# A change to a kernel

A Trainium2 kernel in raw Bass. Each change is traced through the code before it is run; then its result is given, and at the end why.

## The kernel

This version passes the check below. Parts that the changes do not touch are left out, as marked.

~~~python
from contextlib import ExitStack
import numpy as np
import concourse.bass as bass
from concourse import mybir
F32 = mybir.dt.float32
BF16 = mybir.dt.bfloat16
I32 = mybir.dt.int32
U32 = mybir.dt.uint32
ALU = mybir.AluOpType
ACT = mybir.ActivationFunctionType
AX = mybir.AxisListType
ds = bass.ds
P = 128
N = 3125
D = 256
NB = -(-N // P)
# ... lines 17 to 20 left out
ET = 4
EG = ET * P
NG = (E + NB * (EG - 1)) // EG
UN = 4
# ... lines 25 to 30 left out
F = 1024
FC = F // P
KC = D // P
NE = 8
CAP = max(1, -(-5 * N // (4 * NE)))
# ... lines 36 to 42 left out
TW = D + H
# ... lines 44 to 67 left out
QC = QR + QM
# ... lines 69 to 71 left out
RING = 12
QP = 32
ST = 3 * QP
# ... lines 75 to 109 left out
    def sb(name, shape, dt=F32):
        return ctx.enter_context(nc.sbuf_tensor(stage + name, shape, dt))
# ... lines 112 to 120 left out
    def sem(name):
        sems.append(nc.alloc_semaphore(stage + name))
        return sems[-1]
# ... lines 124 to 143 left out
        self.nc, self.C, self.A, self.p = nc, C, A, p
# ... lines 145 to 222 left out
        to = below[:, b:b + 1] if b else below[:, NB:NB + 1]
# ... lines 224 to 231 left out
        sb, ps, sem = alloc(nc, ctx, "sort_")
# ... lines 233 to 238 left out
        to = [sb(f"to{k}", [P, 1], I32) for k in range(2)]
# ... lines 240 to 325 left out
def stage_encode_count(nc, C, A):
    with ExitStack() as ctx:
        sb, ps, sem = alloc(nc, ctx, "encode_")
# ... lines 329 to 578 left out
        sb, ps, sem = alloc(nc, ctx, "mix_")
        one = sb("one", [P, 1])
        xn = [sb(f"xn{k}", [P, D]) for k in range(2)]
        oh = [sb(f"ohl{k}", [P, ST]) for k in range(2)]
        xT = [sb(f"xT{k}", [P, KC * P]) for k in range(2)]
# ... lines 584 to 831 left out
        sb, ps, sem = alloc(nc, ctx, f"scores{layer}_")
# ... lines 833 to 902 left out
        sb, ps, sem = alloc(nc, ctx, f"dense{layer}_")
# ... lines 904 to 1002 left out
def stage_attend(nc, C, A, table, layer):
    with ExitStack() as ctx:
        sb, ps, sem = alloc(nc, ctx, f"attend{layer}_")
        ix = [sb(f"ix{k}", [P, ET, 2], I32) for k in range(UN)]
        G = [sb(f"G{k}", [P, ET, TW]) for k in range(UN)]
# ... lines 1008 to 1031 left out
        with nc.Block(no_gpsimd_drain=True) as block:
# ... lines 1033 to 1148 left out
            def _(act):
                with when_near(C, act, 0):
                    def front(g, k):
# ... lines 1152 to 1154 left out
                        nc.scalar.activation(pen[k % 2][:, :], p_oT[:, :], ACT.Copy, bias=-1.0).then_inc(s_cp, 1)
# ... lines 1156 to 1220 left out
def stage_between(nc, C, A):
    with ExitStack() as ctx:
        sb, ps, sem = alloc(nc, ctx, "between_")
# ... lines 1224 to 1229 left out
        s_w = sem("s_w"); s_wa = sem("s_wa"); s_wac = sem("s_wac"); s_den = sem("s_den"); s_h = sem("s_h")
        s_t = sem("s_t"); s_tc = sem("s_tc"); s_f = sem("s_f"); s_row = sem("s_row")
        s_rowd = sem("s_rowd")
        feat = C.feat[:, :].rearrange("p (b h d) -> p b h d", h=H, d=HW)
        with nc.Block(no_gpsimd_drain=True) as block:
            @block.sync
            def _(sp):
# ... lines 1237 to 1239 left out
                sp.dma_start(cols[:, :], A["b1"].rearrange("(c p) -> p c", p=P), allow_slow_non_contiguous=True).then_inc(s_w, 16)
# ... lines 1241 to 1245 left out
            def _(v):
# ... lines 1247 to 1251 left out
                def divide(b):
# ... lines 1253 to 1255 left out
                    nc.vector.tensor_tensor(h1[b % 3][:, :].rearrange("p (h d) -> p h d", h=H), a,
                                            den[:, b * H:(b + 1) * H].unsqueeze(2).broadcast_to([P, H, HD]), ALU.mult).then_inc(s_h, 1)
# ... lines 1258 to 1269 left out
            def _(act):
                act.wait_ge(s_w, 64)
                for b in range(NB):
# ... lines 1273 to 1275 left out
                    for c in range(KC):
                        nc.scalar.activation(hT[b % 2][:, c * P:c * P + P], p_t[b % 2][:, c * P:c * P + P], ACT.Relu, bias=cols[:, c:c + 1]).then_inc(s_tc, 1)
            @block.tensor
            def _(pe):
                def turn(b):
                    pe.wait_ge(s_h, b + 1)
                    if b >= 2:
                        pe.wait_ge(s_tc, (b - 1) * KC)
# ... lines 1284 to 1291 left out
                for b in range(NB):
                    pe.wait_ge(s_tc, (b + 1) * KC)
# ... lines 1294 to 1300 left out
def stage_route(nc, C, A):
    with ExitStack() as ctx:
        sb, ps, sem = alloc(nc, ctx, "route_")
        bias = sb("bias2", [P, D]); den = sb("den2", [P, NB * H])
# ... lines 1305 to 1308 left out
        xT = [sb(f"xTr{k}", [P, KC * P]) for k in range(2)]
        lg = sb("lg", [P, NB, NE]); top = sb("top", [P, NB]); cand = sb("cand", [P, NB, NE]); ahead = sb("ahead", [P, NE])
        ixf = sb("ixf", [P, NB]); ex = sb("ex", [P, NB, NE]); sm = sb("sm", [P, NB])
        one = sb("one", [P, NB, NE]); up = sb("up", [P, P]); onesq = sb("onesq2", [P, P])
# ... lines 1313 to 1319 left out
        s_xa = sem("s_xa"); s_t = sem("s_t"); s_tc = sem("s_tc"); s_l = sem("s_l"); s_lc = sem("s_lc"); s_one = sem("s_one"); s_cs = sem("s_cs")
        s_ex0 = sem("s_ex0"); s_ex1 = sem("s_ex1"); s_lane = sem("s_lane"); s_mark = sem("s_mark"); s_in = sem("s_in"); s_tab = sem("s_tab"); s_out = sem("s_out"); s_xad = sem("s_xad"); s_nil = sem("s_nil")
        s_fill = sem("s_fill"); s_next = sem("s_next")
        with nc.Block(no_gpsimd_drain=True) as block:
            @block.sync
            def _(sp):
                sp.dma_start(bias[:, :], A["b2"].partition_broadcast(P)).then_inc(s_w, 16)
# ... lines 1327 to 1336 left out
                for e in range(2):
                    sp.dma_start(C.ew2[e][:, :, :], A["ew2"][e * F:(e + 1) * F, :].rearrange("(c p) f -> p c f", p=P)).then_inc(s_next, 16)
# ... lines 1339 to 1357 left out
            def _(v):
# ... lines 1359 to 1375 left out
                def shifted(b):
                    v.wait_ge(s_e1, b + 1)
                    nc.vector.tensor_tensor(t1[b % 2][:, :], t1[b % 2][:, :], bias[:, :], ALU.add).then_inc(s_e2, 1)
# ... lines 1379 to 1414 left out
                v.wait_ge(s_l, NB)
# ... lines 1416 to 1418 left out
                nc.vector.tensor_reduce(top[:, :], lg[:, :, :], AX.X, ALU.max).then_inc(s_top, 1)
                nc.vector.tensor_scalar(ahead[:, :], C.iota[:, 0:NE], float(-NE), None, ALU.add).then_inc(s_top, 1)
                v.wait_ge(s_top, 2)
                nc.vector.tensor_tensor(ex[:, :, :], lg[:, :, :], top[:, :].unsqueeze(2).broadcast_to([P, NB, NE]), ALU.subtract).then_inc(s_ex0, 1)
                nc.vector.tensor_tensor(cand[:, :, :], lg[:, :, :], top[:, :].unsqueeze(2).broadcast_to([P, NB, NE]), ALU.is_equal).then_inc(s_top, 1)
# ... lines 1424 to 1433 left out
                nc.vector.tensor_tensor(one[:, :, :], one[:, :, :], val[:, :].unsqueeze(2).broadcast_to([P, NB, NE]), ALU.mult).then_inc(s_one, 1)
# ... lines 1435 to 1448 left out
                nc.vector.tensor_tensor(pos3[:, :, :], pos3[:, :, :], one[:, :, :], ALU.mult).then_inc(s_v, 1)
# ... lines 1450 to 1484 left out
            def _(act):
                for b in range(NB + 1):
# ... lines 1487 to 1489 left out
                    if b >= 1:
                        act.wait_ge(s_t, b)
                        if b >= 3:
                            act.wait_ge(s_l, b - 2)
                        nc.scalar.copy(xT[(b - 1) % 2][:, :], p_t[(b - 1) % 2][:, 0:KC * P]).then_inc(s_tc, 1)
# ... lines 1495 to 1497 left out
            def _(pe):
                pe.wait_ge(s_w, 48)
                def turn(b):
                    pe.wait_ge(s_xa, b + 1)
                    if b >= 2:
                        pe.wait_ge(s_tc, b - 1)
# ... lines 1504 to 1507 left out
                for b in range(NB):
                    if b + 1 < NB:
                        turn(b + 1)
                    pe.wait_ge(s_tc, b + 1)
                    for kc in range(KC):
                        t = nc.tensor.matmul(p_l[:, b * NE:b * NE + NE], xT[b % 2][:, kc * P:kc * P + P], gw[:, kc, :], start=(kc == 0), stop=(kc == KC - 1))
                    t.then_inc(s_l, 1)
# ... lines 1515 to 1530 left out
def stage_experts(nc, C, A):
    with ExitStack() as ctx:
        sb, ps, sem = alloc(nc, ctx, "experts_")
        TS = TF + 1; wide = [P] * TF + [LEFT]
        w1, w2, b1, b2, dst = C.ew1, C.ew2, C.eb1, C.eb2, C.edst
        xi = C.exi
        xT = sb("xTe", [P, KC, CAP]); hT = sb("hTe", [P, FC, CAP])
# ... lines 1538 to 1541 left out
        s_t = sem("s_t"); s_tc = sem("s_tc"); s_h = sem("s_h"); s_hc = sem("s_hc")
# ... lines 1543 to 1559 left out
        with nc.Block(no_gpsimd_drain=True) as block:
            @block.sync
            def _(sp):
# ... lines 1563 to 1567 left out
                for e in range(NE):
                    k = e % 2
                    if e + 2 < NE:
                        sp.wait_ge(s_h, (e + 1) * FC)
# ... lines 1572 to 1575 left out
                    if e + 2 < NE:
                        sp.wait_ge(s_y, (e + 1) * TS)
                        sp.dma_start(w2[k][:, :, :], A["ew2"][(e + 2) * F:(e + 3) * F, :].rearrange("(c p) f -> p c f", p=P)).then_inc(s_w2[k], 16)
# ... lines 1579 to 1608 left out
            def _(v):
                nc.vector.memset(onesq[:, :], 1.0).then_inc(s_q, 1)
                def boundaries():
                    nc.vector.tensor_scalar(qi[:, :], dst[:, :], QP.bit_length() - 1, None, ALU.arith_shift_right).then_inc(s_b, 1)
# ... lines 1613 to 1701 left out
                def shared(p, bias, share, out, w):
                    done, n = tiles[0] + 1, 6 * tiles[0]
                    tiles[0] += 1
                    nc.vector.tensor_tensor(y[0:w, :], p, bias, ALU.add).then_inc(s_yc, 1)
# ... lines 1706 to 1737 left out
            def _(act):
                for e in range(NE):
                    act.wait_ge(s_t, e + 1)
                    nc.scalar.copy(xT[:, :, :], p_t[:, :, 0:CAP]).then_inc(s_tc, 1)
                    for c in range(FC):
                        act.wait_ge(s_h, e * FC + c + 1)
                        nc.scalar.activation(hT[:, c, :], p_h[:, c % 2, 0:CAP], ACT.Relu, bias=b1[:, e, c:c + 1]).then_inc(s_hc, 1)
            @block.tensor
            def _(pe):
                def turn(e):
                    k = e % 2
                    pe.wait_ge(s_x[k], 16 * TS * (e // 2 + 1))
                    if e >= 1:
                        pe.wait_ge(s_tc, e)
# ... lines 1752 to 1756 left out
                def hidden(e):
                    k = e % 2
                    pe.wait_ge(s_tc, e + 1)
                    if e >= 2:
                        pe.wait_ge(s_w1[k], 16 * (e // 2))
                    for c in range(FC):
                        n = e * FC + c
                        if n >= 2:
                            pe.wait_ge(s_hc, n - 1)
                        for kc in range(KC):
                            m = nc.tensor.matmul(p_h[:, c % 2, 0:CAP], w1[k][:, kc, c * P:c * P + P], xT[:, kc, :], start=(kc == 0), stop=(kc == KC - 1))
                        m.then_inc(s_h, 1)
                        if n == FC - 2:
                            pe.wait_ge(s_q, 2)
                            pe.wait_ge(s_b, QK + 6)
                            nc.tensor.matmul(p_q[:, 0:QN + 2], onesq[:, :], below[:, :], start=True, stop=True).then_inc(s_tot, 1)
# ... lines 1773 to 1790 left out
def stage_gated_in(nc, C, A):
    with ExitStack() as ctx:
        sb, ps, sem = alloc(nc, ctx, "gated_in_")
# ... lines 1794 to 1797 left out
        xn = [sb(f"xng{k}", [P, D]) for k in range(2)]; xT = [sb(f"xTg{k}", [P, KC * P]) for k in range(2)]
# ... lines 1799 to 1805 left out
        s_one = sem("s_one"); s_xn = sem("s_xn"); s_t = sem("s_t"); s_tc = sem("s_tc"); s_a = sem("s_a"); s_row = sem("s_row"); s_x = sem("s_x")
# ... lines 1807 to 1809 left out
        with nc.Block(no_gpsimd_drain=True) as block:
# ... lines 1811 to 1839 left out
            def _(gp):
# ... lines 1841 to 1855 left out
                for b in range(NB + late):
                    if b == late - 2:
# ... lines 1858 to 1864 left out
                        nc.gpsimd.tensor_copy(b3S[QP:QP + 1, :], b3[:, :]).then_inc(s_bs, 1)
# ... lines 1866 to 1868 left out
                        nc.gpsimd.tensor_copy(b3S[2 * QP:2 * QP + 1, :], b3[:, :]).then_inc(s_bs, 1)
# ... lines 1870 to 1874 left out
            def _(v):
# ... lines 1876 to 1893 left out
                def residual(b, k):
                    v.wait_ge(s_xn, b + 1)
                    x = C.X[:, b * D:(b + 1) * D]
                    nc.vector.tensor_tensor(x, x, xn[k][:, :], ALU.add).then_inc(s_x, 1)
# ... lines 1898 to 1920 left out
            def _(act):
# ... lines 1922 to 1929 left out
                def normal(b, k):
# ... lines 1931 to 1934 left out
                    nc.scalar.activation(xn[k][:, :], C.X[:, b * D:(b + 1) * D], ACT.Identity, bias=off[:, b:b + 1], scale=rstd[:, b:b + 1]).then_inc(s_xn, 1)
                def back(b, k):
# ... lines 1937 to 1939 left out
                    nc.scalar.copy(xT[k][:, :], p_t[k][:, 0:KC * P]).then_inc(s_tc, 1)
# ... lines 1941 to 1959 left out
            def _(pe):
# ... lines 1961 to 1968 left out
                def turn(b, k):
                    pe.wait_ge(s_xn, b + 1)
                    if b >= 2:
                        pe.wait_ge(s_tc, b - 1)
                    for c in range(KC):
                        t = nc.tensor.transpose(p_t[k][:, c * P:c * P + P], xn[k][:, c * P:c * P + P], C.ident[:, :])
                    t.then_inc(s_t, 1)
                def products(b, k):
                    pe.wait_ge(s_tc, b + 1)
# ... lines 1978 to 1980 left out
                    for a, lo, w in ((0, 0, D), (1, D, 2 * D)):
                        for kc in range(KC):
                            nc.tensor.matmul(p_a[k][:, a, 0:w], xT[k][:, kc * P:kc * P + P], w3[:, kc, lo:lo + w], start=(kc == 0), stop=False)
# ... lines 1984 to 1991 left out
def stage_strips(nc, C, A):
    with ExitStack() as ctx:
        sb, ps, sem = alloc(nc, ctx, "strips_")
        G = [C.Wd[:, k * FC * D:(k + 1) * FC * D].rearrange("p (h d) -> p h d", h=H) for k in range(NE)] + [sb(f"G{k}", [P, H, 2 * D]) for k in range(NE, RING)]
        row = [sb(f"row{k}", [ST, H, P], BF16) for k in range(RR)]; ipt = sb("ipt", [ST, P]); ip = sb("ip", [ST, 1])
        oh = [sb(f"oh{k}", [P, H, QP]) for k in range(4)]; nil = sb("nil", [P, 2 * D], BF16)
        ohT = [sb(f"ohT{k}", [ST, H * P], BF16) for k in range(2)]
        tv = [sb(f"tv{k}", [P, H, D]) for k in range(2)]; wrs = [sb(f"wrs{k}", [ST, H, D], BF16) for k in range(3)]
        sv = [sb(f"sv{k}", [P, H, 2 * D]) for k in range(2)]
        total = sb("total", [P, 2 * D]); h = total[:, 0:D]; den = total[:, D:2 * D]; U = [sb(f"U{k}", [P, D]) for k in range(2)]
# ... lines 2002 to 2008 stand in the diff
        Gs = sb("Gs", [P, 1, 2 * D]); s_gs = sem("s_gs")
        s_row = [sem(f"s_row{k}") for k in range(RR)]; s_ip = sem("s_ip"); s_wr = [sem(f"s_wr{k}") for k in range(3)]; s_oT = sem("s_oT"); s_nil = sem("s_nil"); s_oh = sem("s_oh"); s_b = sem("s_b"); s_t = sem("s_t")
# ... lines 2011 to 2022 stand in the diff
        def wide(g):
            return H if g % QC < QR else 1
        def slot(g):
            b, i = divmod(g, QC)
            return b * BS + min(i, QR)
# ... lines 2028 to 2036 left out
        def rows(g):
            return G[slot(g) % RING][:, 0:wide(g), :] if g % QC <= QR else Gs[:, :, :]
        def each_step(group, tail):
# ... lines 2040 to 2042 left out
                for back in (3, 2, 1):
                    if b >= back:
                        tail(b - back, i + (back - 1) * QC)
            last, one, two = NB - 1, QC, 2 * QC
            for b, i in ((last, 0), (last - 2, two), (last, 1), (last - 2, two + 1), (last - 1, one + 2), (last, 2), (last - 1, one + 3), (last, 3),
# ... lines 2048 to 2055 stand in the diff
            def _(sp):
                with when_even(C, sp, 1):
                    def load_row(g):
                        if g >= RR:
                            sp.wait_ge(s_oT, g - RR + 1)
                        sp.dma_start(row[g % RR][:, :, :].rearrange("p j e -> p (j e)"),
                                     C.dlr_d[g * H:(g + 1) * H, :].rearrange("j e -> (j e)").partition_broadcast(ST)).then_inc(s_row[g % RR], 16)
                    def load_wr(b):
                        for s in range(3):
                            sp.dma_start(wrs[b % 3][s * QP:(s + 1) * QP, :, :],
                                         C.wr_d[s, b * P:(b + 1) * P, :].rearrange("(j p) d -> p j d", p=QP)).then_inc(s_wr[b % 3], 16)
# ... lines 2067 to 2077 left out
                    sp.dma_start(b1[:, :], A["fb1"].rearrange("(c p) -> p c", p=P), allow_slow_non_contiguous=True).then_inc(s_w, 16)
# ... lines 2079 to 2082 left out
                    for g in range(RR, (NB + 3) * QC + 3):
# ... lines 2084 to 2093 left out
                        for e in range(NE):
                            if last_of(e) + 8 == g:
                                sp.wait_ge(s_use, last_of(e) + 1)
                                sp.dma_start(C.Wd[:, e * FC * D:(e + 1) * FC * D].rearrange("p (c d) -> p c d", d=D),
                                             A["fWd"][e * F:(e + 1) * F, :].rearrange("(c p) d -> p c d", p=P)).then_inc(s_Wd, 16)
                        b, i = divmod(g - 22, QC)
# ... lines 2100 to 2110 stand in the diff
                with when_even(C, gp, 1):
                    for g in range(NG4):
                        b, i = divmod(g, QC)
                        n = slot(g)
                        if n >= RING and i <= QR:
                            gp.wait_ge(s_use, last_user(n - RING) + 1)
                        for j in range(strips(g)):
                            index = C.ixq[:, b * H + j, i, 0:1] if i < QR else C.mixed[:, b, 0:1]
                            gp.indirect_dma_start(out=G[n % RING][:, j, :], out_offset=None, in_=C.tab3[:, :],
# ... lines 2120 to 2124 left out
            def _(v):
                with when_even(C, v, 1):
                    def masks(g):
# ... lines 2128 to 2134 left out
                        nc.vector.tensor_tensor(oh[g % 4][:, :, :], C.iota[:, 0:QP].unsqueeze(1).broadcast_to([P, H, QP]),
                                                C.dlq[:, b * H:(b + 1) * H, i:i + 1].broadcast_to([P, H, QP]), ALU.is_equal).then_inc(s_oh, 1)
                    nc.vector.tensor_tensor(ipt[:, :], C.ident[0:ST, :], C.iota[0:ST, :], ALU.mult).then_inc(s_ip, 1)
# ... lines 2138 to 2140 left out
                    for s in range(1, 3):
                        nc.vector.tensor_scalar(ip[s * QP:(s + 1) * QP, :], ip[s * QP:(s + 1) * QP, :], float(-s * QP), None, ALU.add).then_inc(s_ip, 1)
                    v.wait_ge(s_ip, 4)
                    def add(g):
# ... lines 2145 to 2148 left out
                        nc.vector.tensor_tensor(tv[g % 2][:, 0:wide(g), :], rows(g)[:, :, 0:D], p_b[:, 0:wide(g), :], ALU.add).then_inc(s_t, 1)
# ... lines 2150 to 2158 left out
                    def tail(b, i):
# ... lines 2160 to 2174 left out
                        if i == 3:
                            if b == 0:
                                v.wait_ge(s_w, 96)
                                v.wait_ge(s_wg, 2)
                                nc.vector.tensor_copy(wgp[:, :, 0:NE], wgt[:, :, :]).then_inc(s_wg, 1)
# ... lines 2180 to 2194 left out
                        if i == QC + 3:
# ... lines 2196 to 2198 left out
                            if b >= 2:
                                v.wait_ge(s_t2, b - 1)
                            nc.vector.tensor_scalar(xn[b % 2][:, :], x, mv2[:, 0:1], rstd2[:, 0:1], ALU.subtract, ALU.mult).then_inc(s_xn, 1)
                        if i == 2 * QC + 3:
                            v.wait_ge(s_l, b + 1)
                            nc.vector.tensor_tensor(C.lg[:, b, :], ffn(b)[:, 512:512 + NE], bg[:, :], ALU.add).then_inc(s_lg, 1)
# ... lines 2205 to 2207 left out
                    nc.vector.memset(wgp[:, :, :], 0.0).then_inc(s_wg, 1)
                    nc.vector.tensor_reduce(sel[:, :], C.ident[:, :].rearrange("p (s e) -> p e s", e=QP)[:, 0:NE, :], AX.X, ALU.add).then_inc(s_wg, 1)
# ... lines 2210 to 2212 left out
            def _(act):
                with when_even(C, act, 1):
                    def group(g):
# ... lines 2216 to 2218 left out
                        nc.scalar.activation(p_s[:, 0:wide(g), :], tv[g % 2][:, 0:wide(g), :], ACT.Sigmoid).then_inc(s_s2, 1)
                        if g >= 2:
                            act.wait_ge(s_sg, g - 1)
                        nc.scalar.activation(sv[g % 2][:, 0:wide(g), D:2 * D], tv[g % 2][:, 0:wide(g), :], ACT.Sigmoid).then_inc(s_s, 1)
                    def tail(b, i):
                        if i == 0:
# ... lines 2225 to 2228 left out
                            nc.scalar.activation(total[:, D:2 * D], p_sg[b % 2][:, D:2 * D], ACT.Copy, bias=1e-6).then_inc(s_tot, 1)
# ... lines 2230 to 2235 left out
                        if i == QC + 4:
                            act.wait_ge(s_t2, b + 1)
                            if b >= 1:
                                act.wait_ge(s_h, FC * b)
                            nc.scalar.copy(xT[:, :], ffn(b)[:, 0:KC * P]).then_inc(s_tc, 1)
# ... lines 2241 to 2252 stand in the diff
                                act.wait_ge(s_l, b)
# ... lines 2254 to 2261 stand in the diff
                            nc.scalar.copy(rowed(b)[:, 512:F], ffn(b)[:, 512:F]).then_inc(s_hr, 1)
                    each_step(group, tail)
            @block.tensor
            def _(pe):
                with when_even(C, pe, 1):
# ... lines 2267 to 2277 left out
                    def sums(g):
# ... lines 2279 to 2284 left out
                        for j in range(H):
                            t = nc.tensor.matmul(p_sg[b % 2][j * QP:(j + 1) * QP, :], oh[g % 4][:, j, :], sv[g % 2][:, j % wide(g), :],
                                                 start=(i == 0), stop=(i == QC - 1), tile_position=(0, j * QP))
# ... lines 2288 to 2297 left out
                    def tail(b, i):
                        if i == QC + 4:
# ... lines 2300 to 2302 left out
                            elif b >= 1:
                                pe.wait_ge(s_hr, 2 * b - 1)
                            for c in range(KC):
                                t = nc.tensor.transpose(ffn(b)[:, c * P:c * P + P], xn[b % 2][:, c * P:c * P + P], C.ident[:, :])
                            t.then_inc(s_t2, 1)
                        if QC + 5 <= i < QC + 8:
                            if i == QC + 5:
                                if b == 0:
                                    pe.wait_ge(s_w, 96)
                                pe.wait_ge(s_tc, b + 1)
                            if i == QC + 6 and 1 <= b < NB - 1:
                                pe.wait_ge(s_hr, 2 * b)
                            for q in range(3 * (i - QC - 5), min(3 * (i - QC - 4), FC)):
                                for kc in range(KC):
                                    t = nc.tensor.matmul(ffn(b)[:, q * P:q * P + P], w1[:, kc, q * P:q * P + P], xT[:, kc * P:kc * P + P], start=(kc == 0), stop=(kc == KC - 1))
                                t.then_inc(s_h, 1)
                        if i == 2 * QC:
                            if b == 0:
                                pe.wait_ge(s_wg, 3)
                            pe.wait_ge(s_he, FC * b + FC)
# ... lines 2323 to 2341 stand in the diff
                    each_step(group, tail)
def stage_gated(nc, C, A):
    with ExitStack() as ctx:
        sb, ps, sem = alloc(nc, ctx, "gated_")
        C.acc3 = C.Wd[:, 0:NB * 2 * D]; C.wr3 = sb("wr3", [P, NB * 3 * D], BF16)
        C.ix = sb("ixall", [P, NG * ET, 2], I32); C.dl = sb("dlall", [P, NG * ET])
        s_wr = sem("s_wr"); s_ix = sem("s_ix"); s_dl = sem("s_dl"); s_store = sem("s_store")
        G = [sb(f"G{k}", [P, ET, 2 * D]) for k in range(UN - 1)] + [C.Wd[:, NB * 2 * D:NB * 2 * D + ET * 2 * D].rearrange("p (c d) -> p c d", d=2 * D)]
# ... lines 2350 to 2352 left out
        tv = sb("tv", [P, ET, D])
# ... lines 2354 to 2359 left out
        tables = Tables(nc, C, A, sb, sem, p_sg[0], [G[k][:, :, :].rearrange("p c d -> p (c d)") for k in range(3)])
# ... lines 2361 to 2372 left out
        with nc.Block(no_gpsimd_drain=True) as block:
# ... lines 2374 to 2388 left out
            def _(gp):
                with when_even(C, gp, 0):
                    tables.gpsimd()
                    gp.wait_ge(s_ix, 16 * NG)
                    for g in range(NG):
                        if g >= UN:
                            gp.wait_ge(s_use, g - UN + 1)
                        for j in range(ET):
                            gp.indirect_dma_start(out=G[g % UN][:, j, :], out_offset=None, in_=C.tab3[:, :],
                                                  in_offset=bass.IndirectOffsetOnAxis(ap=C.ix[:, g * ET + j, 0:1], axis=0)).then_inc(s_g[g % UN], 16)
            @block.vector
            def _(v):
                with when_even(C, v, 0):
# ... lines 2402 to 2420 left out
                    def step(g, k):
# ... lines 2422 to 2424 left out
                        nc.vector.tensor_tensor(tv[:, :, :], G[k][:, :, 0:D], p_b[k % 2][:, :, :], ALU.add).then_inc(s_t, 1)
# ... lines 2426 to 2428 left out
                        nc.vector.tensor_tensor(sv[k % 2][:, :, 0:D], G[k][:, :, D:2 * D], sv[k % 2][:, :, D:2 * D], ALU.mult).then_inc(s_use, 1)
# ... lines 2430 to 2436 left out
            def _(act):
                with when_even(C, act, 0):
# ... lines 2439 to 2444 left out
                    def step(g, k):
                        act.wait_ge(s_t, g + 1)
                        from_step(2, act, s_sg, g, g - 1)
                        nc.scalar.activation(sv[k % 2][:, :, D:2 * D], tv[:, :, :], ACT.Sigmoid).then_inc(s_s, 1)
# ... lines 2449 to 2489 left out
def hidden_loops(nc, w1, b1, xT, HT, p_t, p_h, s_t, s_tc, s_h, s_hc, s_used):
    def matmuls(pe, b, k):
        pe.wait_ge(s_tc, b + 1)
        for a in range(2):
            from_step(2, pe, s_hc, b, b * 2 - 3 + a)
            for c in range(4):
                q = a * 4 + c
                for kc in range(KC):
                    t = nc.tensor.matmul(p_h[k % 2][:, a, c * P:c * P + P], w1[:, kc, q * P:q * P + P], xT[k % 2][:, kc * P:kc * P + P],
                                         start=(kc == 0), stop=(kc == KC - 1))
            t.then_inc(s_h, 1)
    def copy_x(act, b, k):
        act.wait_ge(s_t, b + 1)
        from_step(2, act, s_h, b, b * 2 - 2)
        nc.scalar.copy(xT[k % 2][:, :], p_t[k % 2][:, 0:KC * P]).then_inc(s_tc, 1)
    def gelu(act, b, k):
        from_step(2, act, s_used, b, b - 1)
        for a in range(2):
            act.wait_ge(s_h, b * 2 + a + 1)
            for c in range(4):
                q = a * 4 + c
                t = nc.scalar.activation(HT[k % 2][:, q * P:q * P + P], p_h[k % 2][:, a, c * P:c * P + P], ACT.Gelu, bias=b1[:, q:q + 1])
            t.then_inc(s_hc, 1)
    return matmuls, copy_x, gelu
def stage_gate(nc, C, A):
    with ExitStack() as ctx:
        sb, ps, sem = alloc(nc, ctx, "gate_")
# ... lines 2517 to 2525 left out
        xT = [sb(f"xT{k}", [P, KC * P]) for k in range(2)]
        HT = [sb(f"HT{k}", [P, FC * P]) for k in range(2)]
        w1 = sb("w1", [P, KC, F]); b1 = sb("b1", [P, FC]); wgt = sb("wg", [P, FC, NE]); bg = sb("bg", [P, NE])
        gam = sb("gam", [P, D]); bet = sb("bet", [P, D]); xf = sb("xf", [P, NB * D])
        p_t = [ps(f"p_t{k}", [P, 512]) for k in range(2)]; p_h = [ps(f"p_h{k}", [P, 2, 512]) for k in range(2)]; p_l = ps("p_l", [P, 512]); p_r = ps("p_r", [P, 512])
        hrow = sb("hrow", [P, F]); s_tr = sem("s_tr"); s_hr = sem("s_hr"); s_hd = sem("s_hd"); s_xd = sem("s_xd"); s_Wd = sem("s_Wd")
        s_xn = sem("s_xn"); s_t = sem("s_t"); s_tc = sem("s_tc"); s_h = sem("s_h"); s_hc = sem("s_hc"); s_l = sem("s_l"); s_lc = sem("s_lc")
        s_wd = sem("s_wd")
        matmuls, copy_x, gelu = hidden_loops(nc, w1, b1, xT, HT, p_t, p_h, s_t, s_tc, s_h, s_hc, s_l)
        with nc.Block(no_gpsimd_drain=True) as block:
            @block.sync
            def _(sp):
                with when_even(C, sp, 0):
# ... lines 2539 to 2546 left out
                    sp.dma_start(b1[:, :], A["fb1"].rearrange("(c p) -> p c", p=P), allow_slow_non_contiguous=True).then_inc(s_wd, 16)
                    sp.dma_start(wgt[:, :, :], A["fWg"].rearrange("(c p) e -> p c e", p=P)).then_inc(s_wd, 16)
                    sp.dma_start(bg[:, :], A["fbg"].partition_broadcast(P)).then_inc(s_wd, 16)
                    for b in range(4, NB):
                        sp.wait_ge(s_ur, b - 3)
                        load_u(b)
                    for e in range(NE):
# ... lines 2554 to 2559 stand in the diff
                    for b in range(NB):
                        gp.wait_ge(s_hr, 2 * b + 2)
                        gp.dma_start(C.hx_d[b * P:(b + 1) * P, 0:F], hrow[:, :]).then_inc(s_hd, 16)
                    gp.wait_ge(s_q, NB * 5)
                    gp.dma_start(C.hx_d[:, F:F + D].rearrange("(b p) d -> p b d", p=P), C.X[:, :].rearrange("p (b d) -> p b d", d=D)).then_inc(s_xd, 16)
                    gp.wait_ge(s_hd, 16 * NB)
                    gp.wait_ge(s_xd, 16)
            @block.vector
            def _(v):
                with when_even(C, v, 0):
# ... lines 2570 to 2627 left out
                    v.wait_ge(s_l, NB)
# ... lines 2629 to 2631 left out
            def _(act):
                with when_even(C, act, 0):
# ... lines 2634 to 2641 left out
                    def rows(b):
                        for a in range(2):
                            act.wait_ge(s_tr, 2 * b + a + 1)
                            if a == 0 and b >= 1:
                                act.wait_ge(s_hd, 16 * b)
                            nc.scalar.copy(hrow[:, a * 512:(a + 1) * 512], p_r[:, :]).then_inc(s_hr, 1)
# ... lines 2648 to 2665 left out
            def _(pe):
                with when_even(C, pe, 0):
                    pe.wait_ge(s_wd, 64)
                    def front(b, k):
                        pe.wait_ge(s_xn, b + 1)
                        from_step(2, pe, s_tc, b, b - 1)
                        for c in range(KC):
                            t = nc.tensor.transpose(p_t[k][:, c * P:c * P + P], xf[:, b * D + c * P:b * D + c * P + P], C.ident[:, :])
                        t.then_inc(s_t, 1)
                    def gate(b, k):
                        pe.wait_ge(s_hc, b * 2 + 2)
                        for q in range(FC):
                            t = nc.tensor.matmul(p_l[:, b * NE:b * NE + NE], HT[k][:, q * P:q * P + P], wgt[:, q, :], start=(q == 0), stop=(q == FC - 1))
                        t.then_inc(s_l, 1)
                        for a in range(2):
                            if 2 * b + a >= 1:
                                pe.wait_ge(s_hr, 2 * b + a)
                            for c in range(4):
                                q = a * 4 + c
                                t = nc.tensor.transpose(p_r[:, c * P:c * P + P], HT[k][:, q * P:q * P + P], C.ident[:, :])
# ... lines 2686 to 2696 left out
def stage_dense(nc, C, A, out):
    with ExitStack() as ctx:
        sb, ps, sem = alloc(nc, ctx, "dense_")
        Wd = C.Wd; lg = C.lg
# ... lines 2701 to 2703 left out
        one = sb("one", [P, NB, NE]); tot = sb("tot", [P, NB, NE]); run = sb("run", [P, NE, NB]); pos3 = sb("pos3", [P, NB, NE])
# ... lines 2705 to 2710 left out
        bd = sb("bd", [P, NE * D]); hx = [sb(f"hx{k}", [P, F + D]) for k in range(4)]; HT = [sb(f"HT{k}", [P, F]) for k in range(2)]
# ... lines 2712 to 2717 left out
        with nc.Block(no_gpsimd_drain=True) as block:
# ... lines 2719 to 2723 left out
            def _(gp):
                nc.gpsimd.memset(up[:, :], 1.0).then_inc(s_pl, 1)
                nc.gpsimd.iota(vali[:, :], pattern=[[P, NB]], base=0, channel_multiplier=1).then_inc(s_pl, 1)
                gp.wait_ge(s_pl, 2)
                nc.gpsimd.affine_select(out=up[:, :], in_=up[:, :], compare_op=ALU.is_gt, fill=0.0, base=0,
                                        pattern=[[1, P]], channel_multiplier=-1).then_inc(s_pl, 1)
                gp.wait_ge(s_room, 12)
                def gather(t):
# ... lines 2732 to 2737 stand in the diff
                    gp.wait_ge(s_fin, t + 1)
                    gp.indirect_dma_start(out=out[:, :], out_offset=bass.IndirectOffsetOnAxis(ap=where[:, t:t + 1], axis=0),
                                          in_=y[t % 2][:, :], in_offset=None, bounds_check=N - 1, oob_is_err=False).then_inc(s_yd[t % 2], 16)
                    if t + 4 < NT:
                        gather(t + 4)
# ... lines 2743 to 2745 left out
            def _(v):
# ... lines 2747 to 2751 left out
                nc.vector.tensor_reduce(top[:, :], lg[:, :, :], AX.X, ALU.max).then_inc(s_top, 1)
                nc.vector.tensor_scalar(ahead[:, :], C.iota[:, 0:NE], float(-NE), None, ALU.add).then_inc(s_top, 1)
                v.wait_ge(s_top, 2)
                nc.vector.tensor_tensor(ex[:, :, :], lg[:, :, :], top[:, :].unsqueeze(2).broadcast_to([P, NB, NE]), ALU.subtract).then_inc(s_ex0, 1)
                nc.vector.tensor_tensor(cand[:, :, :], lg[:, :, :], top[:, :].unsqueeze(2).broadcast_to([P, NB, NE]), ALU.is_equal).then_inc(s_top, 1)
# ... lines 2757 to 2763 left out
                nc.vector.tensor_tensor(one[:, :, :], C.iota[:, 0:NE].unsqueeze(1).broadcast_to([P, NB, NE]),
                                        ixf[:, :].unsqueeze(2).broadcast_to([P, NB, NE]), ALU.is_equal).then_inc(s_v, 1)
                v.wait_ge(s_v, 4)
                nc.vector.tensor_tensor(one[:, :, :], one[:, :, :], val[:, :].unsqueeze(2).broadcast_to([P, NB, NE]), ALU.mult).then_inc(s_one, 1)
# ... lines 2768 to 2799 left out
                nc.vector.tensor_tensor(pos3[:, :, :], pos3[:, :, :], one[:, :, :], ALU.mult).then_inc(s_v, 1)
# ... lines 2801 to 2836 left out
                def take(t):
# ... lines 2838 to 2846 left out
                    nc.vector.scalar_tensor_tensor(out=y[k][:, :], in0=y[k][:, :], scalar=share[:, t:t + 1], in1=hx[t % 4][:, F:F + D], op0=ALU.mult, op1=ALU.add).then_inc(s_fin, 1)
# ... lines 2848 to 2854 left out
            def _(act):
                act.wait_ge(s_nil, 1)
                for k in range(4):
# ... lines 2858 to 2860 left out
                    for lo in range(0, F + D, 512):
                        nc.scalar.copy(hx[k][:, lo:min(lo + 512, F + D)], nil[:, 0:min(512, F + D - lo)]).then_inc(s_room, 1)
                for t in range(NT):
                    if t >= 2:
                        act.wait_ge(s_y, t - 1)
                    for a in range(2):
                        act.wait_ge(s_t, t * 2 + a + 1)
                        nc.scalar.copy(HT[t % 2][:, a * 512:(a + 1) * 512], p_t[t % 2][:, a, :]).then_inc(s_hc, 1)
# ... lines 2869 to 2911 left out
def build(nc, A, out):
    C = Consts()
    C.edge_rows = P * EC + P * QC
    def dram(name, shape, dt=F32):
        return nc.dram_tensor(name, shape, dt, kind="Internal").ap()
    C.edges = dram("edges_d", (C.edge_rows, 2), I32)
    C.gtab_d = dram("gtab_d", (2, GC * P), I32)
    C.tab1 = dram("tab1_d", (NP, TW))
    C.tab2 = dram("tab2_d", (NP, TW))
    C.tab3 = dram("tab3_d", (NP, 2 * D))
    C.rise_d = dram("rise_d", (NB * H, P))
    C.u_d = dram("u_d", (NP, D))
    C.wr_d = dram("wr_d", (3, NP, D), BF16)
    C.hx_d = dram("hx_d", (NP, F + D))
    C.dlr_d = dram("dlr_d", (NB * QC * H, P), BF16)
    C.agg_d = dram("agg_d", (NP, 2 * D))
    C.xa_d = dram("xa_d", (NP, D))
    C.ffn_out = dram("ffn_out_d", (NE * CAP, D))
    with ExitStack() as ctx:
        sb, ps, sem = alloc(nc, ctx)
        C.X = sb("X", [P, NB * D])
        C.ident = sb("ident", [P, P]); C.bigi = sb("bigi", [P, P], BF16); C.identb = sb("identb", [P, P], BF16); C.iota = sb("iota", [P, P]); C.lab = sb("lab", [P, NB])
        C.gofs = sb("gofs", [1, GC * P], I32); C.gblk = sb("gblk_r", [1, GC * P], I32)
        C.gblkb = sb("gblkb", [P, GC * P], I32); C.gbase = sb("gbase", [P, GC * P])
        C.kept = sb("kept", [P, NB]); C.back = sb("back", [P, NB], I32)
        C.unsorted = sb("unsorted", [P, 1], I32); C.even = sb("even", [P, 1], I32)
        with ExitStack() as first:
# ... lines 2939 to 2963 left out
            ahead = ExitStack()
            def early(name, shape, dt=F32):
                return ahead.enter_context(nc.sbuf_tensor(name, shape, dt, side="right"))
            C.ew1 = [early(f"ew1_{k}", [P, KC, F]) for k in range(2)]; C.ew2 = [early(f"ew2_{k}", [P, FC, D]) for k in range(2)]
            C.eb1 = early("eb1", [P, NE, FC]); C.eb2 = early("eb2", [P, NE * D]); C.edst = early("edst", [P, EC], I32)
# ... lines 2969 to 2975 stand in the diff
            stage_experts(nc, C, A)
            ahead.close()
            stage_gated_in(nc, C, A)
            C.Wd = ctx.enter_context(nc.sbuf_tensor("Wd", [P, NE * FC * D], F32, side="right"))
            stage_strips(nc, C, A)
# ... lines 2981 to 2983 left out
def laid_out(inputs):
# ... lines 2985 to 2991 left out
    return {
# ... lines 2993 to 2996 left out
        "b1": a["L0_gnn_b1"], "W2": a["L0_gnn_W2"], "W2T": a["L0_gnn_W2"].T, "alr2": heads(a["L0_gnn_al2"], a["L0_gnn_ar2"]), "b2": a["L0_gnn_b2"],
        "gate_w": a["L0_ffn_gate_w"], "gate_b": a["L0_ffn_gate_b"], "ew1": a["L0_ffn_w1"].reshape(NE * D, F), "eb1": a["L0_ffn_b1"],
        "ew2": a["L0_ffn_w2"].reshape(NE * F, D), "eb2": a["L0_ffn_b2"],
# ... lines 3000 to 3003 left out
        "fWd": a["L1_ffn_Wd"].reshape(NE * F, D), "fbd": a["L1_ffn_bd"],
# ... lines 3005 to 3019 left out
~~~

## The check

Each version is built for the chip and then run in the instruction-level simulator with its race detector on. The run must end, and the outputs must be finite and agree with the reference within bounds. A version can fail by a data race, a semaphore race, a deadlock, NaN or inf, wrong values, a read of memory that it has not written, or a refusal by the build. The simulator fills memory that was never written with NaN and refuses most reads of bytes that still belong to an earlier tile. The race detector takes semaphore waits and drains, with what follows from them, as order. Queue order serves between TensorE's matmuls and transposes, except in the row-tile case below; on another engine it does not order a compute instruction's write after an earlier compute instruction's read, whatever the distance. It also counts as data races, when nothing orders them, two engines on one PSUM bank and 32-partition quadrant, reads included; two matmuls from different row tiles of one tiling mode into one bank and quadrant; and two Pool instructions in which different Q7 cores both read or both write the same 16 partitions, the cores being counted from each operand's start partition. A wait on an engine's compute instruction covers its earlier compute instructions. Most reads of SBUF or PSUM bytes last written under another tensor's name are refused, padding included.

## Change 1, to the kernel above

~~~diff
--- before.py
+++ after.py
@@ -2002,7 +2002,7 @@
         gam = sb("gam", [P, D]); bet = sb("bet", [P, D]); w1 = sb("w1", [P, KC, F]); wgt = sb("wg", [P, FC, NE]); bg = sb("bg", [P, NE])
         b1 = sb("b1", [P, FC]); wgp = sb("wgp", [P, FC, QP]); sel = sb("sel", [P, NE]); LT = sb("LT", [P, P])
         st = sb("st", [P, 6]); mv = sb("mv", [P, 2]); rstd = sb("rstd", [P, 1]); st2 = sb("st2", [P, 6]); mv2 = sb("mv2", [P, 2]); rstd2 = sb("rstd2", [P, 1])
-        xn = [sb(f"xn{k}", [P, D]) for k in range(2)]; xT = sb("xT", [P, KC * P]); HT = sb("HT", [P, F]); hrow = sb("hrow", [P, F])
+        xn = [sb(f"xn{k}", [P, D]) for k in range(2)]; xT = sb("xT", [P, KC * P]); HT = sb("HT", [P, F])
         p_b = ps("p_b", [P, H, D]); p_s = ps("p_s", [P, H, D])
         p_sg = [ps(f"p_sg{k}", [P, 2 * D]) for k in range(2)]; p_h = ps("p_h", [P, F])
         s_g = [sem(f"s_g{k}") for k in range(RING)]
@@ -2011,12 +2011,14 @@
         s_s = sem("s_s"); s_s2 = sem("s_s2"); s_use = sem("s_use"); s_sg = sem("s_sg"); s_tot = sem("s_tot")
         s_u = [sem(f"s_u{k}") for k in range(2)]; s_w = sem("s_w"); s_wg = sem("s_wg"); s_l4 = sem("s_l4"); s_lt = sem("s_lt"); s_d = sem("s_d"); s_ur = sem("s_ur"); s_var = sem("s_var"); s_std = sem("s_std")
         s_q = sem("s_q"); s_var2 = sem("s_var2"); s_std2 = sem("s_std2"); s_n = sem("s_n"); s_xn = sem("s_xn"); s_tr = sem("s_tr"); s_hr = sem("s_hr"); s_hd = sem("s_hd"); s_xd = sem("s_xd"); s_Wd = sem("s_Wd")
-        s_t2 = sem("s_t2"); s_tc = sem("s_tc"); s_h = sem("s_h"); s_he = sem("s_he"); s_l = sem("s_l"); s_lg = sem("s_lg")
+        s_t2 = sem("s_t2"); s_tc = sem("s_tc"); s_h = sem("s_h"); s_he = sem("s_he"); s_l = sem("s_l"); s_lg = sem("s_lg"); s_last2 = sem("s_last2")
         BS = QR + 1
         def ffn(b):
             return p_s[:, :, :].rearrange("p h d -> p (h d)") if b == NB - 1 else p_h
         def rowed(b):
-            return tv[0][:, :, :].rearrange("p h d -> p (h d)") if b == NB - 1 else hrow[:, :]
+            return G[NE + 1][:, :, :].rearrange("p h d -> p (h d)")[:, 0:F] if b == NB - 2 else C.hrow[:, :]
+        def hidden(b):
+            return G[NE][:, :, :].rearrange("p h d -> p (h d)") if b == NB - 1 else HT
         def strips(g):
             b, i = divmod(g, QC)
             return min(H, QB - b * H) if i < QR else 1 if i == QR else 0
@@ -2048,8 +2050,8 @@
                          (last - 2, two + 2), (last - 2, two + 3), (last - 1, one + 4), (last - 2, two + 4), (last - 2, two + 5), (last, one + 2), (last, one + 3),
                          (last - 1, one + 5), (last - 1, one + 6), (last - 1, one + 7), (last, one + 4), (last - 1, one + 9),
                          (last, one + 5), (last, one + 6), (last, one + 7),
-                         (last - 1, two), (last - 1, two + 1), (last - 1, two + 2), (last - 1, two + 3), (last - 1, two + 4), (last - 1, two + 5),
-                         (last, one + 9), (last, two), (last, two + 1), (last, two + 2), (last, two + 3), (last, two + 4), (last, two + 5)):
+                         (last - 1, two), (last - 1, two + 1), (last, one + 9), (last - 1, two + 2), (last - 1, two + 3), (last - 1, two + 4),
+                         (last, two), (last, two + 1), (last - 1, two + 5), (last, two + 2), (last, two + 3), (last, two + 4), (last, two + 5)):
                 tail(b, i)
         with nc.Block(no_gpsimd_drain=True) as block:
             @block.sync
@@ -2100,11 +2102,12 @@
                         if i == 0 and 2 <= b < NB + 2:
                             n = b - 2
                             sp.wait_ge(s_q, 6 * n + 6)
-                            sp.dma_start(C.hx_d[n * P:(n + 1) * P, F:F + D], C.X[:, n * D:(n + 1) * D]).then_inc(s_xd, 16)
+                            sp.dma_start(C.hx_d[n * P:(n + 1) * P, F:F + D], C.X[:, n * D:(n + 1) * D]).then_inc(C.s_rows if n == NB - 1 else s_xd, 16)
                             sp.wait_ge(s_hr, 2 * n + 2)
-                            sp.dma_start(C.hx_d[n * P:(n + 1) * P, 0:F], rowed(n)).then_inc(s_hd, 16)
-                    sp.wait_ge(s_xd, 16 * NB)
-                    sp.wait_ge(s_hd, 16 * NB)
+                            sp.dma_start(C.hx_d[n * P:(n + 1) * P, 0:F], rowed(n)).then_inc(C.s_rows if n == NB - 1 else s_last2 if n == NB - 2 else s_hd, 16)
+                    sp.wait_ge(s_xd, 16 * (NB - 1))
+                    sp.wait_ge(s_hd, 16 * (NB - 2))
+                    sp.wait_ge(s_last2, 16)
                     sp.wait_ge(s_Wd, 16 * NE)
             @block.gpsimd
             def _(gp):
@@ -2241,12 +2244,12 @@
                         if i == QC + 9:
                             if b == 0:
                                 act.wait_ge(s_w, 96)
-                            else:
+                            elif b < NB - 1:
                                 act.wait_ge(s_l4, b)
                                 act.wait_ge(s_tr, 2 * b)
                             act.wait_ge(s_h, FC * b + FC)
                             for q in range(FC):
-                                nc.scalar.activation(HT[:, q * P:q * P + P], ffn(b)[:, q * P:q * P + P], ACT.Gelu, bias=b1[:, q:q + 1]).then_inc(s_he, 1)
+                                nc.scalar.activation(hidden(b)[:, q * P:q * P + P], ffn(b)[:, q * P:q * P + P], ACT.Gelu, bias=b1[:, q:q + 1]).then_inc(s_he, 1)
                         if i == 2 * QC + 1:
                             act.wait_ge(s_l4, b + 1)
                             if b >= 1:
@@ -2254,8 +2257,8 @@
                             nc.scalar.copy(LT[:, :], ffn(b)[:, 0:P]).then_inc(s_lt, 1)
                         if i == 2 * QC + 3:
                             act.wait_ge(s_tr, 2 * b + 1)
-                            if 1 <= b < NB - 1:
-                                act.wait_ge(s_hd, 16 * b)
+                            if b >= 1 and b != NB - 2:
+                                act.wait_ge(s_hd, 16 * min(b, NB - 2))
                             nc.scalar.copy(rowed(b)[:, 0:512], ffn(b)[:, 0:512]).then_inc(s_hr, 1)
                         if i == 2 * QC + 5:
                             act.wait_ge(s_tr, 2 * b + 2)
@@ -2323,19 +2326,19 @@
                             for a in range(FC // H):
                                 for j in range(H):
                                     q = a * H + j
-                                    t = nc.tensor.matmul(ffn(b)[j * QP:(j + 1) * QP, 0:P], wgp[:, q, :], HT[:, q * P:q * P + P],
+                                    t = nc.tensor.matmul(ffn(b)[j * QP:(j + 1) * QP, 0:P], wgp[:, q, :], hidden(b)[:, q * P:q * P + P],
                                                          start=(a == 0), stop=(a == FC // H - 1), tile_position=(0, j * QP))
                             t.then_inc(s_l4, 1)
                         if i == 2 * QC + 2:
                             pe.wait_ge(s_lt, b + 1)
                             nc.tensor.matmul(ffn(b)[:, 512:512 + NE], LT[:, :], sel[:, :], start=True, stop=True).then_inc(s_l, 1)
                             for q in range(4):
-                                t = nc.tensor.transpose(ffn(b)[:, q * P:q * P + P], HT[:, q * P:q * P + P], C.ident[:, :])
+                                t = nc.tensor.transpose(ffn(b)[:, q * P:q * P + P], hidden(b)[:, q * P:q * P + P], C.ident[:, :])
                             t.then_inc(s_tr, 1)
                         if i == 2 * QC + 4:
                             pe.wait_ge(s_lg, b + 1)
                             for q in range(4, FC):
-                                t = nc.tensor.transpose(ffn(b)[:, q * P:q * P + P], HT[:, q * P:q * P + P], C.ident[:, :])
+                                t = nc.tensor.transpose(ffn(b)[:, q * P:q * P + P], hidden(b)[:, q * P:q * P + P], C.ident[:, :])
                             t.then_inc(s_tr, 1)
                     expand(0)
                     expand(1)
@@ -2554,6 +2557,7 @@
                         sp.dma_start(C.Wd[:, e * FC * D:(e + 1) * FC * D].rearrange("p (c d) -> p c d", d=D),
                                      A["fWd"][e * F:(e + 1) * F, :].rearrange("(c p) d -> p c d", p=P)).then_inc(s_Wd, 16)
                     sp.wait_ge(s_Wd, 16 * NE)
+                    sp.sem_inc(C.s_rows, 32)
             @block.gpsimd
             def _(gp):
                 with when_even(C, gp, 0):
@@ -2732,6 +2736,7 @@
                     gp.indirect_dma_start(out=hx[t % 4][:, :], out_offset=None, in_=C.hx_d[:, :],
                                           in_offset=bass.IndirectOffsetOnAxis(ap=where[:, t:t + 1], axis=0), bounds_check=N - 1, oob_is_err=False).then_inc(s_x[t % 4], 16)
                 gp.wait_ge(s_where, 2)
+                gp.wait_ge(C.s_rows, 32)
                 for t in range(4):
                     gather(t)
                 for t in range(NT):
@@ -2969,7 +2974,7 @@
             C.exi = [early(f"exi{k}", [P, TF + 1, D]) for k in range(2)]; C.ewhere = early("ewhere", [P, NX], I32); C.eshare = early("eshare", [P, NX])
             stage_route(nc, C, A)
         sb, ps, sem = alloc(nc, ctx)
-        C.lg = sb("lg", [P, NB, NE])
+        C.lg = sb("lg", [P, NB, NE]); C.hrow = sb("hrow", [P, F]); C.s_rows = sem("s_rows")
         with ExitStack() as second:
             sb, ps, sem = alloc(nc, second)
             C.ixq = sb("ixq", [P, QN, QR, 2], I32); C.mixed = sb("mixed", [P, NB + 1, 2], I32); C.dlq = sb("dlq", [P, QN, QC])
~~~

### Trace

1. The diff in order.
- `hrow` leaves the strips allocation.
- `s_last2` is new. `rowed(b)` becomes G[9] columns 0:F for b = NB-2 and `C.hrow` otherwise. `hidden(b)` is G[8] for b = NB-1 and `HT` otherwise.
- The closing tail list is reordered.
- The SP row stores get new semaphores, and the waits at the end of the stage change.
- The ACT Gelu writes `hidden(b)` and waits less for the last block.
- The `s_hd` wait before the row copy changes.
- PE reads `hidden(b)` in three places.
- stage_gate's SP adds 32 to `C.s_rows`.
- stage_dense's Pool waits for 32 before its gathers.
- build allocates `C.hrow` (4 KiB per partition) and `C.s_rows`.

2. Constants. N = 3125 gives NB = 25, so the last block is 24 and NB-2 is 23. FC = 8 and KC = 2. `tv[0]` `[P, H, D]` formerly flattened to a row of F = 1024, so H = 4. G[8] and G[9] are `sb(f"G{k}", [P, H, 2 * D])`, 2048 floats each. G[9] is cut to `[:, 0:F]`. G[8] is indexed by `q * P:q * P + P` with q up to 7, so it ends at 1024. Both shapes fit. All are fp32 in SBUF, legal for an ACT output, a PE operand and a DMA source.

3. The reordered list. Before: six steps of block 23, then seven of block 24. After: (23,two), (23,two+1), (24,one+9), (23,two+2), (23,two+3), (23,two+4), (24,two), (24,two+1), (23,two+5), (24,two+2) to (24,two+5). That is again 13, with none lost or doubled.

4. Can G[8] still be in use when Gelu of block 24 writes it? ACT first does `act.wait_ge(s_h, FC * b + FC)` = 200. PE's eighth product follows `pe.wait_ge(s_tc, b + 1)` = 25. That copy follows `act.wait_ge(s_t2, b + 1)`, and the transposes read `xn`, which VectorE writes at (24, QC+3). The closing list comes after the group steps, so by then VectorE has issued its group work, including `rows(g)` in `add`. A wait on its instruction covers the earlier ones. The gathers were awaited by their consumers; those wait lines are left out, as is the rest of `add`. The printed reads of G are VectorE's. G[8] closes.

5. G[9] for block 23: the first write is at (23,two+3), after (24,one+9) on the same ACT queue, which has already met s_h = 200. The same chain covers G[9]. The Wd loads go to slots 0 to 7 of `C.Wd` only, so they touch neither.

6. The removed Gelu waits for block 24: `s_l4` 24 and `s_tr` 48. They protected HT against PE's reads of block 23. Block 24 no longer writes HT, so HT needs no wait. For b = 1 to 23 `elif b < NB - 1` keeps them; b = 23 waits s_l4 23 and s_tr 46. PSUM is also separate: Gelu 24 reads p_s while PE works in p_h for block 23.

7. ACT and PE through the new list.
- PE (23,two) waits s_he 192 and posts s_l4 24.
- ACT (23,two+1) waits it and posts s_lt 24. ACT (24,one+9) then brings s_he to 200.
- PE (23,two+2) waits s_lt 24 and posts s_l 24, s_tr 47. VectorE posts s_lg 24.
- ACT (23,two+3) waits s_tr 47 and posts s_hr 47.
- PE (23,two+4) waits s_lg 24 and posts s_tr 48. PE (24,two) waits s_he 200 and posts s_l4 25.
- ACT (24,two+1) waits s_l4 25 and s_l 24 and posts s_lt 25. ACT (23,two+5) waits s_tr 48 and posts s_hr 48.
- PE (24,two+2) waits s_lt 25 and posts s_l 25, s_tr 49. PE (24,two+4) waits s_lg 25 and posts s_tr 50.

Each wait listed here is met by a step earlier in the closing list, which all these engines follow, so there is no cycle. Every one of these semaphores is raised by one engine in its order.

8. LT is shared by both blocks. ACT rewrites it for block 24 after `act.wait_ge(s_l, b)` = 24, which PE posts on the matmul that read block 23's LT. No overwrite under a read.

9. PSUM banks. p_s and p_h are two banks each.
- PE (24,two) writes p_s bank 0 after s_he 200, so Gelu has finished there.
- ACT (23,two+5) reads p_h bank 1 while PE may be in p_s.
- PE (24,two+2) writes p_s bank 0 after s_lt 25, and bank 1 after Gelu.
- VectorE reads columns 512:520 (bank 1) while ACT copies 0:512 (bank 0); PE's bank-1 transposes wait `s_lg`. The Trainium skill's PSUM page puts the conflict at one bank and quadrant, and no pair shares one unordered.

10. Row buffer counts. Blocks 0 to 22 store from `C.hrow` on `s_hd`: 23 × 16 = 368. For b = 22 ACT waits 352, blocks 0 to 21. For b = 23 there is no wait, as G[9] is fresh. For b = 24 it waits 16 × min(24, 23) = 368, so block 22's store is out. SP issues that store after s_hr 46, well before. No two stores on `s_hd` can make an early count: the store of block b follows s_hr 2b+2, and ACT's copy for b has already waited 16b.

11. SP end waits: s_xd 384 = 24 × 16 (blocks 0 to 23), s_hd 368, s_last2 16 for block 23. Each total equals its increments. The G[9] source is therefore drained before its tile is released.

12. The two stores left in flight are block 24's X part and hidden part, 16 each on `C.s_rows`. Do their sources survive the stage? `C.X` and `C.hrow` belong to the outer `ctx`. Does anything rewrite them before the gather? Nothing printed in the skipped `when_even(C, ..., 0)` branches or in stage_dense does; stage_gate's `hrow` is its own tile. The other hx_d writer, stage_gate's Pool, is in the branch not taken.

13. Pool in stage_dense: `gp.wait_ge(C.s_rows, 32)` stands before `gather(t)`. On the strips path 32 needs both DMAs complete; the skill's DMA page says that only the full count means the data landed. On the other path `sp.sem_inc(C.s_rows, 32)` supplies 32, and gate's own hx stores are awaited by its Pool. The branches exclude each other, so 32 is never met by a mix. `C.s_rows` is allocated on `ctx`, outside the stage stacks; the clearing code of `alloc` is left out. `sem_inc` appears on no other printed line.

14. Is `C.hrow` written before it is read? ACT fills both halves (s_hr 2n+1, 2n+2) and SP waits `2 * n + 2`. G[9] likewise at 48. The first write for block 0 has no predecessor.

15. Space. Strips trades one 4 KiB tile for another. Experts, gated_in, gated, gate and dense each gain 4 KiB. The totals cannot be formed, because lines such as those of stage_gated and the sizes QR, QN and E are left out.

16. Weighing. No fault was found. The riskiest access is Gelu of block 24 writing G[8] with the two old waits dropped; `act.wait_ge(s_h, FC * b + FC)` closes it through xn. Residual risks are the 4 KiB in stages such as gated and the unseen semaphore handling. The forecast is a pass.

Verdict before the run: it passes the check (chance of passing: 82 in 100).

### Result

The version passed the check. It also gave the right result on a Trainium2 chip.

## Why change 1 passed

A near version failed with a semaphore race:

~~~text
SemaphoreRace: Activation (I-37058) waits for semaphore $153 strips_s_hd >= 368, which can be met by SP (I-28525) (incremented it to 368) and also by SP (I-28529) (incremented it to 384): on hardware the wait may pass after either.
~~~

From that version to this one:

~~~diff
--- before.py
+++ after.py
@@ -2012,5 +2012,5 @@
         s_u = [sem(f"s_u{k}") for k in range(2)]; s_w = sem("s_w"); s_wg = sem("s_wg"); s_l4 = sem("s_l4"); s_lt = sem("s_lt"); s_d = sem("s_d"); s_ur = sem("s_ur"); s_var = sem("s_var"); s_std = sem("s_std")
         s_q = sem("s_q"); s_var2 = sem("s_var2"); s_std2 = sem("s_std2"); s_n = sem("s_n"); s_xn = sem("s_xn"); s_tr = sem("s_tr"); s_hr = sem("s_hr"); s_hd = sem("s_hd"); s_xd = sem("s_xd"); s_Wd = sem("s_Wd")
-        s_t2 = sem("s_t2"); s_tc = sem("s_tc"); s_h = sem("s_h"); s_he = sem("s_he"); s_l = sem("s_l"); s_lg = sem("s_lg")
+        s_t2 = sem("s_t2"); s_tc = sem("s_tc"); s_h = sem("s_h"); s_he = sem("s_he"); s_l = sem("s_l"); s_lg = sem("s_lg"); s_last2 = sem("s_last2")
         BS = QR + 1
         def ffn(b):
@@ -2105,7 +2105,8 @@
                             sp.dma_start(C.hx_d[n * P:(n + 1) * P, F:F + D], C.X[:, n * D:(n + 1) * D]).then_inc(C.s_rows if n == NB - 1 else s_xd, 16)
                             sp.wait_ge(s_hr, 2 * n + 2)
-                            sp.dma_start(C.hx_d[n * P:(n + 1) * P, 0:F], rowed(n)).then_inc(C.s_rows if n == NB - 1 else s_hd, 16)
+                            sp.dma_start(C.hx_d[n * P:(n + 1) * P, 0:F], rowed(n)).then_inc(C.s_rows if n == NB - 1 else s_last2 if n == NB - 2 else s_hd, 16)
                     sp.wait_ge(s_xd, 16 * (NB - 1))
-                    sp.wait_ge(s_hd, 16 * (NB - 1))
+                    sp.wait_ge(s_hd, 16 * (NB - 2))
+                    sp.wait_ge(s_last2, 16)
                     sp.wait_ge(s_Wd, 16 * NE)
             @block.gpsimd
~~~

The easiest place to break was the reuse of `C.hrow` by block 24. ACT overwrites it at `2 * QC + 3` after waiting `16 * min(b, NB - 2)` = 368, meant to prove that block 22's store has read it.

Block 23 stages its row in G[9], and its ACT copy skips the `s_hd` wait. SP can therefore issue block 23's store while block 22's is in flight. In the near version both raised `s_hd`: block 22 to 368, block 23 to 384. These are likely I-28525 and I-28529 in the message, which says the wait "may pass after either".

The rule comes from the message and from the Trainium skill's DMA page: with two DMAs in flight on one semaphore, the later one's partial increments can fill the earlier one's count. `C.hrow` could then be overwritten while still being stored.

Here `s_last2 if n == NB - 2` removes that second source. `s_hd` carries blocks 0 to 22 only, 23 × 16 = 368, so 368 needs all of them. Before each of the stores of blocks 1 to 22, ACT has waited 16b, so they do not overlap on `s_hd`. SP collects block 23 with `sp.wait_ge(s_last2, 16)`.

At the consumer, `gp.wait_ge(C.s_rows, 32)` is the full total of block 24's two stores.

The trace in hindsight. The forecast was right. Step 10 decided it: it counted `s_hd` as 23 × 16 = 368 and saw that no two stores on it overlap. It did not say that block 23 on `s_hd` would break that, and step 16 put the main risk on Gelu's write to G[8] instead.

Step 10's "as `G[9]` is fresh" is false: slot 9 of the ring held gathered rows; what holds is that no earlier row store reads it, and step 5's chain orders the write.

Step 4 rested partly on left-out lines: the rest of `add` and PE's wait before the `xn` transposes. Step 12 and step 15 also leaned on unprinted lines. The pass settles those for this run, the 4 KiB growth and the semaphore handling included.

To carry over. When a change moves one block of a stream of stores to a second buffer and drops its wait, check whether its DMA still raises the semaphore by which the old buffer's reuse is judged; if both can be in flight, use a separate semaphore or wait for the full count of both.
